# A change to a kernel

A Trainium2 kernel in raw Bass. Each change is traced through the code before it is run; then its result is given, and at the end why.

## The inputs

From the reference program:

~~~python
kernel_name = 'mk_adaln_attn_ffn_d1_seqx_r8_04c0f9'
~~~

The reference program's inputs, by name, type and shape:

~~~text
x: float32 [8, 128, 128]
itok_B_0_63: int32 [8]
condB_zX: float32 [8]
condB_zY: float32 [8]
condB_zR: float32 [8]
L0_cond_W: float32 [64, 128, 128]
L0_cond_b: float32 [64, 128]
L0_attn_Wq: float32 [128, 128]
L0_attn_bq: float32 [128]
L0_attn_Wk: float32 [128, 128]
L0_attn_bk: float32 [128]
L0_attn_Wv: float32 [128, 128]
L0_attn_bv: float32 [128]
L0_attn_Wo: float32 [128, 128]
L0_attn_bo: float32 [128]
L0_attn_Wq_lsr: float32 [16, 8, 32]
L0_attn_Wk_lsr: float32 [16, 8, 32]
L0_ffn_Wg: float32 [128, 8]
L0_ffn_W1: float32 [8, 128, 256]
L0_ffn_W2: float32 [8, 128, 256]
L0_ffn_W3: float32 [8, 256, 128]
~~~

## The kernel

This version passes the check below. Parts that the changes do not touch are left out, as marked.

~~~python
import concourse.bass as bass
from concourse import mybir
from contextlib import ExitStack
def adaln_attention_reaction_moe(
    nc: bass.Bass,
    x: bass.AP,
    category: bass.AP,
    coef_x: bass.AP,
    coef_y: bass.AP,
    coef_r: bass.AP,
    cond_w: bass.AP,
    cond_b: bass.AP,
# ... lines 13 to 27 left out
):
# ... lines 29 to 31 left out
    I32 = mybir.dt.int32
# ... lines 33 to 36 left out
    B, T, D = x.shape
    CATS = cond_w.shape[0]
    H, DH, RANK = wq_lsr.shape
    E, _, HID = w1.shape
    PAIRS = B // 2
    HALF = B // 2
    QR = 4
    QC = H // QR
    SLOTS = 2 * E
    GROUPS = 2 * QR
    PARTS = 3
    STACK = PARTS * PARTS * DH
# ... lines 49 to 52 left out
    with ctx:
        def sb(name, shape, dt=F32):
            return ctx.enter_context(nc.sbuf_tensor(name, shape, dt))
        def pb(name):
            return ctx.enter_context(nc.psum_tensor(name, [128, 512], F32))
# ... lines 58 to 64 stand in the diff
        cond_w_sb = sb("cond_w_sb", [D, B, D])
# ... lines 66 to 74 left out
        w_gate_sb = sb("w_gate_sb", [D, E])
        w12_nat = sb("w12_nat", [D, 2, E, HID])
        w3_sb = sb("w3_sb", [128, E, 2, D])
        ident = sb("ident", [128, 128])
        ident_b = sb("ident_b", [128, 128], BF16)
        causal_b = sb("causal_b", [T, QC, T], BF16)
        head_rows = sb("head_rows", [128, H])
# ... lines 82 to 89 stand in the diff
        wkT = sb("wkT", [D, 128])
# ... lines 91 to 98 left out
        hT = sb("hT", [D, B, T])
# ... lines 100 to 109 stand in the diff
        probs = sb("probs", [T, 2, QC, T])
        row_sum = sb("row_sum", [T, 2, QC, QR])
        inv_sum = sb("inv_sum", [T, 2 * H])
        probsT = sb("probsT", [T, 2, QC, T])
        yT_raw = sb("yT_raw", [128, 2, T])
        y_nat = sb("y_nat", [T, 2, D])
        yT = sb("yT", [128, 2, T])
        x1 = sb("x1", [T, 2, D + 2])
        side_sum = sb("side_sum", [T, 2, D])
        react = sb("react", [T, 2, D])
        react_x = sb("react_x", [T, 2, D])
        du_part = sb("du_part", [T, 2, D])
        du = sb("du", [T, 2, D])
        duT = sb("duT", [D, 2, T])
        duT_hi = sb("duT_hi", [D, 2 * T], F32R)
        duT_lo = sb("duT_lo", [D, 2 * T], F32R)
        logits = sb("logits", [T, 2, E])
        top8 = sb("top8", [T, 2, 8])
        top_i = sb("top_i", [T, 2, 8], U32)
        top_f = sb("top_f", [T, 2, 2])
# ... lines 130 to 135 stand in the diff
        silu_u = sb("silu_u", [128, 2, 2 * T])
# ... lines 137 to 144 stand in the diff
        ps_y = [pb("ps_y0"), pb("ps_y1")]
        ps_m = pb("ps_m")
# ... lines 147 to 163 left out
        c_stencil = sem("c_stencil")
        c_iota = sem("c_iota")
        c_zero = sem("c_zero")
# ... lines 167 to 174 left out
        cast_done = sem("cast_done")
# ... lines 176 to 189 left out
        k_cp = sem("k_cp")
        v_mm = sem("v_mm")
        v_cp = sem("v_cp")
        part_cp = [sem(f"part_cp{a}") for a in range(PARTS)]
        rest_done = sem("rest_done")
        q_out = [sem(f"q_out{p}") for p in range(PAIRS)]
# ... lines 196 to 202 stand in the diff
        exp_done = sem("exp_done")
        pT_done = sem("pT_done")
        pT_cp = sem("pT_cp")
        av_done = sem("av_done")
        yraw_cp = sem("yraw_cp")
        inv_done = sem("inv_done")
        ytr_done = sem("ytr_done")
        ynorm_done = sem("ynorm_done")
        yT_mm = sem("yT_mm")
        yT_cp = sem("yT_cp")
        o_done = sem("o_done")
        x1_done = sem("x1_done")
        x1_edges = sem("x1_edges")
# ... lines 216 to 221 stand in the diff
        du_done = sem("du_done")
        duT_mm = sem("duT_mm")
        duT_cp = sem("duT_cp")
# ... lines 225 to 227 left out
        top_done = sem("top_done")
# ... lines 229 to 234 stand in the diff
        gap_tanh = sem("gap_tanh")
# ... lines 236 to 240 left out
        acc_done = sem("acc_done")
# ... lines 242 to 244 left out
        def _(sp):
            def gather_weights(half):
                for b in range(HALF * half, HALF * half + HALF):
# ... lines 248 to 268 stand in the diff
                  .then_inc(out_done, 16)
            sp.dma_start(cat_row[:, :], category.rearrange("(a b) -> a b", a=1)).then_inc(in_cat, 16)
            sp.dma_start(x_nat[:, 0:HALF, :], x[0:HALF].rearrange("b t d -> t b d")).then_inc(in_x[0], 16)
            sp.wait_ge(in_cat, 16)
# ... lines 273 to 290 stand in the diff
            sp.wait_ge(out_done, 16 * PAIRS + 1)
        @block.gpsimd
        def _(pool):
# ... lines 294 to 298 left out
            pool.memset(ident[:, :], 0.0).then_inc(c_id, 1)
            pool.memset(causal_b[:, :, :], 0.0).then_inc(c_causal, 1)
# ... lines 301 to 307 stand in the diff
            pool.wait_ge(c_heads, 1)
            pool.affine_select(out=head_rows[:, :], in_=head_rows[:, :], compare_op=ALU.is_ge, fill=0.0,
                               base=0, pattern=[[-DH, H]], channel_multiplier=1).then_inc(c_heads, 1)
# ... lines 311 to 320 left out
            pool.affine_select(out=causal_b[:, :, :], in_=causal_b[:, :, :], compare_op=ALU.is_ge, fill=MASKED,
                               base=0, pattern=[[0, QC], [-1, T]], channel_multiplier=1).then_inc(c_causal, 1)
            for n, (first, size, base, value) in enumerate(
                    [(0, T, 0, -2.0), (0, T, 1, 1.0), (0, T, -1, 1.0), (0, 1, -1, 2.0), (T - 1, 1, 2 - T, 2.0)]):
                pool.wait_ge(c_stencil, n + 1)
# ... lines 326 to 361 stand in the diff
                act.dma_start(lsr_nat[:, i, :], w.rearrange("h d r -> (h d) r")).then_inc(in_lsr, 16)
# ... lines 363 to 365 left out
            def exps(p, g):
                G = GROUPS * p + g
# ... lines 368 to 375 stand in the diff
                                                accum_out=row_sum[:, g // QR, c, g % QR:g % QR + 1])
                last.then_inc(exp_done, 1)
            def copy_probsT(p, g):
                G = GROUPS * p + g
                act.wait_ge(pT_done, G + 1)
                if g >= 2 or later(p):
                    act.wait_ge(av_done, G - 1)
                nc.scalar.activation(probsT[:, g % 2, :, :], ps_t[:, :].rearrange("j (c i) -> j c i", c=QC), ACT.Copy)\
# ... lines 384 to 401 stand in the diff
                nc.scalar.activation(tanh_u[:, s % 2, :], ps_uv[s % 2][:, 0:2 * T], ACT.Tanh, scale=0.5)\
# ... lines 403 to 422 left out
            def first_part(p):
                act.wait_ge(q_cp, p // 2 + 1)
                act.wait_ge(k_cp, p // 2 + 1)
                nc.scalar.activation(qk_parts[:, p, 0, :, :], qk_all[:, p, :, :], ACT.Copy).then_inc(part_cp[0], 1)
# ... lines 427 to 433 left out
            nc.scalar.activation(lsrT[:, :, :], ps_s[1][0:RANK, 0:256].rearrange("r (i h) -> r i h", i=2), ACT.Copy)\
                .then_inc(lsr_cp, 1)
# ... lines 436 to 483 stand in the diff
            for s in range(SLOTS):
                tanh_slot(PAIRS - 1, s)
# ... lines 486 to 488 left out
        def _(dve):
            def row_max(p, g):
                dve.wait_ge(s_done, GROUPS * p + g + 1)
                nc.vector.tensor_reduce(neg_max[:, g % 2, :], ps_s[g % 2][:, :].rearrange("i (c j) -> i c j", c=QC),
                                        AX, ALU.max, negate=True).then_inc(max_done, 1)
            def copy_probsT(p, g):
                G = GROUPS * p + g
                dve.wait_ge(pT_done, G + 1)
                if g >= 2 or later(p):
# ... lines 498 to 539 stand in the diff
                    dve.wait_ge(react_done, p)
                nc.vector.tensor_copy(coef_p[:, :, :], coef[:, bass.ds(p, 1), :, :]
                                      .rearrange("t p k b -> t (p k) b")).then_inc(coef_staged, 1)
# ... lines 543 to 551 stand in the diff
                    nc.vector.scalar_tensor_tensor(du_part[:, b, :], side_sum[:, b, :], coef_p[:, 0, b:b + 1],
                                                   react_x[:, b, :], ALU.mult, ALU.add).then_inc(dup_done, 1)
# ... lines 554 to 560 stand in the diff
            def split_duT(p):
                if later(p):
                    dve.wait_ge(uv_done, SLOTS * p)
                dve.wait_ge(duT_cp, p + 1)
                flat = duT[:, :, :].rearrange("d b t -> d (b t)")
                nc.vector.tensor_copy(duT_hi[:, :], flat).then_inc(duh_cp, 1)
                dve.wait_ge(duh_cp, p + 1)
                nc.vector.tensor_tensor(duT_lo[:, :], flat, duT_hi[:, :].bitcast(F32), ALU.subtract)\
# ... lines 569 to 577 stand in the diff
                                        top8[:, :, 1:2], ALU.subtract).then_inc(gap_done, 1)
                for b in range(2):
                    last = nc.vector.max_index(top_i[:, b, :], top8[:, b, :], logits[:, b, :])
                last.then_inc(index_done, 1)
# ... lines 582 to 600 stand in the diff
                                               ps_uv[s % 2][:, 0:2 * T], ALU.add, ALU.mult).then_inc(silu_done, 1)
            def gate_hidden(f, s):
                dve.wait_ge(silu_done, SLOTS * f + s + 1)
# ... lines 604 to 630 left out
            def w1_rest(q):
                dve.wait_ge(hi_done, q + 1)
                nc.vector.tensor_tensor(w12_lo[:, 0, 2 * q:2 * q + 2, :], w12_nat[:, 0, 2 * q:2 * q + 2, :],
                                        w12_hi[:, 0, 2 * q:2 * q + 2, :].bitcast(F32), ALU.subtract)\
                    .then_inc(lo_done, 1)
# ... lines 636 to 638 left out
            nc.vector.tensor_copy(ident_b[:, :], ident[:, :]).then_inc(c_id, 1)
            dve.wait_ge(in_cond_b, 32)
# ... lines 641 to 647 stand in the diff
            dve.wait_ge(proj_tr, 1)
            nc.vector.tensor_copy(proj_wT[:, :, :], ps_s[0][:, 0:384].rearrange("d (i h) -> d i h", i=3))\
# ... lines 650 to 661 left out
            nc.vector.tensor_copy(wkT[:, :], ps_y[1][:, 0:128]).then_inc(wk_cp, 1)
# ... lines 663 to 673 stand in the diff
            def rows(i):
                return coef_rows[:, i, :].rearrange("t (p b) -> t p b", b=2)
            nc.vector.tensor_copy(coef[:, :, 0, :], rows(0)).then_inc(coef_done, 1)
            nc.vector.tensor_copy(coef[:, :, 1, :], rows(1)).then_inc(coef_done, 1)
# ... lines 678 to 749 stand in the diff
            mm = nc.tensor.matmul
# ... lines 751 to 783 left out
            def scores(p, g):
# ... lines 785 to 804 stand in the diff
                pe.wait_ge(exp_done, G + 1)
                if g >= 1 or later(p):
                    pe.wait_ge(pT_cp, G)
                for c in range(QC):
                    last = nc.tensor.transpose(ps_t[:, T * c:T * c + T], probs[:, g % 2, c, :], ident[:, :])
                last.then_inc(pT_done, 1)
# ... lines 811 to 857 stand in the diff
                if s == 0:
                    pe.wait_ge(dul_cp, f + 1)
                if s >= 2:
                    pe.wait_ge(hid_done, SLOTS * f + s - 1)
# ... lines 862 to 869 left out
            def expert_down(f, s):
                e, c = s // 2, s % 2
                pe.wait_ge(hid_done, SLOTS * f + s + 1)
                if c == 0 and e >= 2:
                    pe.wait_ge(acc_done, E * f + e - 1)
                for b in range(2):
                    last = mm(ps_y[e % 2][:, D * b:D * b + D], hidden[:, s % 2, b, :], w3_sb[:, e, c, :],
                              start=c == 0 and b == 0, stop=c == 1, skip_group_check=True)
                last.then_inc(y_done, 1)
# ... lines 879 to 910 left out
# ... lines 911 to 940 stand in the diff
            pe.wait_ge(in_w3, 16)
# ... lines 942 to 973 stand in the diff
            for s in range(SLOTS):
# ... lines 975 to 998 left out
~~~

## The check

Each version is built for the chip and then run in the instruction-level simulator with its race detector on. The run must end, and the outputs must be finite and agree with the reference within bounds. A version can fail by a data race, a semaphore race, a deadlock, NaN or inf, wrong values, a read of memory that it has not written, or a refusal by the build. The simulator fills memory that was never written with NaN and refuses most reads of bytes that still belong to an earlier tile.

## Change 1, to the kernel above

~~~diff
--- before.py
+++ after.py
@@ -58,7 +58,14 @@
         def sem(name):
             return ctx.enter_context(nc.semaphore(name))
         def stack_of(p, i, rows):
-            return stack[rows, i, :, :] if p == 1 else stack_kept[rows, i, max(0, p - 1), :, :]
+            return stack[rows, :, i, :, :] if p == 1 else stack_kept[rows, p - 2, :, i, :, :]
+        def group_at(f, s, ahead):
+            n = (s + 9) // 2
+            if s % 2 == 0 or (n >= GROUPS and not ahead):
+                return None
+            return (f + 1, n) if n < GROUPS else (f + 2, n - GROUPS)
+        def tail_bank(s):
+            return ps_y[((s - 1) // 2 + 1) % 2][:, 2 * T:4 * T]
         def later(p):
             return not isinstance(p, int) or p > 0
         x_nat = sb("x_nat", [T, B, D])
@@ -82,8 +89,8 @@
         stencil = sb("stencil", [T, T])
         part_i = sb("part_i", [CATS, 1], I32)
         part_f = sb("part_f", [CATS, 1])
-        expert_i = sb("expert_i", [T, E], I32)
-        expert_f = sb("expert_f", [T, E])
+        expert_i = sb("expert_i", [T, 4, E], I32)
+        expert_f = sb("expert_f", [T, 4, E])
         proj_wT = sb("proj_wT", [D, 3, 128])
         lsrT = sb("lsrT", [RANK, 2, 128])
         fold = sb("fold", [128, 128])
@@ -100,10 +107,11 @@
         qk_all = sb("qk_all", [128, PAIRS, 2, 2 * T])
         qk_parts = sb("qk_parts", [128, PAIRS, PARTS, 2, 2 * T], BF16)
         qk_rest = sb("qk_rest", [128, 2, 2 * T])
-        stack_kept = sb("stack_kept", [STACK, 2, PAIRS - 1, H, 2 * T], BF16)
+        k_head = sb("k_head", [128, 2, QR, QC, T])
+        stack_kept = sb("stack_kept", [STACK, PAIRS - 2, 2, 2, H, T], BF16)
         v_all = sb("v_all", [T, PAIRS, 2, D])
         xbo_all = sb("xbo_all", [T, PAIRS, 2, D])
-        stack = sb("stack", [STACK, 2, H, 2 * T], BF16)
+        stack = sb("stack", [STACK, 2, 2, H, T], BF16)
         v_pad = sb("v_pad", [T, 2 * QC, 160])
         coef_p = sb("coef_p", [T, 4, 2])
         neg_max = sb("neg_max", [T, 2, QC])
@@ -130,6 +138,7 @@
         gap = sb("gap", [T, 2])
         gap_t = sb("gap_t", [T, 2])
         gate2 = sb("gate2", [T, 2, 2])
+        same = sb("same", [T, 4, E])
         pick = sb("pick", [T, 2, 2, E])
         gates = sb("gates", [T, 2, E])
         tanh_u = sb("tanh_u", [128, 2, 2 * T])
@@ -137,8 +146,8 @@
         hidden = sb("hidden", [128, 2, 2, T])
         acc = sb("acc", [T, 2, D])
         result = sb("result", [T, 2, D])
-        q_trip = nc.dram_tensor("q_trip", [PAIRS, PARTS, DH, H, 2 * T], BF16).ap()
-        k_trip = nc.dram_tensor("k_trip", [PAIRS, 2 * PARTS - 1, DH, H, 2 * T], BF16).ap()
+        q_trip = nc.dram_tensor("q_trip", [PAIRS, PARTS, DH, 2, H, T], BF16).ap()
+        k_trip = nc.dram_tensor("k_trip", [PAIRS, 2 * PARTS - 1, DH, 2, H, T], BF16).ap()
         ps_uv = [pb("ps_uv0"), pb("ps_uv1")]
         ps_s = [pb("ps_s0"), pb("ps_s1")]
         ps_t = pb("ps_t")
@@ -196,7 +205,7 @@
         k_out = [sem(f"k_out{p}") for p in range(PAIRS)]
         q_in = [sem(f"q_in{p}") for p in range(PAIRS)]
         k_in = [sem(f"k_in{p}") for p in range(PAIRS)]
-        stack_in = sem("stack_in")
+        stack_in = [sem("stack_in0"), sem("stack_in1")]
         v_staged = sem("v_staged")
         s_done = sem("s_done")
         max_done = sem("max_done")
@@ -216,6 +225,7 @@
         lap_done = sem("lap_done")
         side_done = sem("side_done")
         coef_staged = sem("coef_staged")
+        k_masked = sem("k_masked")
         react_done = sem("react_done")
         rx_done = sem("rx_done")
         dup_done = sem("dup_done")
@@ -229,6 +239,7 @@
         index_done = sem("index_done")
         index_f = sem("index_f")
         gate2_done = sem("gate2_done")
+        compared = sem("compared")
         picked = sem("picked")
         gates_done = sem("gates_done")
         gap_done = sem("gap_done")
@@ -248,21 +259,27 @@
                     cat = sp.value_load(cat_row[0:1, b:b + 1], min_val=0, max_val=CATS - 1)
                     sp.dma_start(cond_w_sb[:, b, :], cond_w[bass.ds(cat, 1), :, :].rearrange("a d h -> (a d) h"))\
                       .then_inc(in_cond_w[b], 16)
-            def k_through_dram(p):
+            def through_dram(p):
                 for a in range(PARTS):
-                    sp.wait_ge(part_cp[a], p + 1)
+                    sp.wait_ge(part_cp[a], p)
                     for row in ([a, a + PARTS] if a < PARTS - 1 else [a]):
-                        sp.dma_start(k_trip[p, row].rearrange("d h t -> h d t"), qk_parts[:, p, a, 1, :])\
-                          .then_inc(k_out[p], 16)
-                sp.wait_ge(k_out[p], 16 * (2 * PARTS - 1))
+                        for b in range(2):
+                            sp.dma_start(k_trip[p, row, :, b].rearrange("d h t -> h d t"),
+                                         qk_parts[:, p, a, 1, T * b:T * b + T]).then_inc(k_out[p], 16)
+                    for b in range(2):
+                        sp.dma_start(q_trip[p, a, :, b].rearrange("d h t -> h d t"),
+                                     qk_parts[:, p, a, 0, T * b:T * b + T]).then_inc(q_out[p], 16)
+                sp.wait_ge(k_out[p], 16 * 2 * (2 * PARTS - 1))
+                sp.wait_ge(q_out[p], 16 * 2 * PARTS)
                 for g in range(PARTS):
                     rows = slice(PARTS * DH * g, PARTS * DH * (g + 1))
-                    sp.dma_start(stack_of(p, 1, rows),
-                                 k_trip[p, g:g + PARTS].rearrange("a d h t -> (a d) h t")).then_inc(k_in[p], 16)
-            def stage_stack(f):
-                for i in range(2):
-                    sp.dma_start(stack[:, i, :, :], stack_kept[:, i, bass.ds(f + 1, 1), :, :]
-                                 .rearrange("k p h t -> k (p h) t")).then_inc(stack_in, 16)
+                    sp.dma_start(stack_of(p, 1, rows), k_trip[p, g:g + PARTS].rearrange("a d b h t -> (a d) b h t"))\
+                      .then_inc(k_in[p], 16)
+                    sp.dma_start(stack_of(p, 0, rows), q_trip[p].rearrange("a d b h t -> (a d) b h t"))\
+                      .then_inc(q_in[p], 16)
+            def stage_stack(f, b):
+                sp.dma_start(stack[:, b, :, :, :], stack_kept[:, bass.ds(f, 1), b, :, :, :]
+                             .rearrange("k p i h t -> k (p i) h t")).then_inc(stack_in[b], 16)
             def store(f):
                 sp.wait_ge(acc_done, E * f + E)
                 sp.dma_start(out[bass.ds(2 * f, 2)].rearrange("b t d -> t b d"), result[:, :, :])\
@@ -273,18 +290,18 @@
             gather_weights(0)
             sp.dma_start(x_nat[:, HALF:B, :], x[HALF:B].rearrange("b t d -> t b d")).then_inc(in_x[1], 16)
             gather_weights(1)
-            k_through_dram(0)
             for i, w in enumerate((w1, w2)):
                 sp.dma_start(w12_nat[:, i, :, :], w.rearrange("e d h -> d e h")).then_inc(in_w12[i], 16)
             sp.dma_start(w3_sb[:, :, :, :], w3.rearrange("e (c h) d -> h e c d", c=2)).then_inc(in_w3, 16)
             for p in range(1, PAIRS):
-                k_through_dram(p)
+                through_dram(p)
             for p in range(2, PAIRS):
                 sp.wait_ge(k_in[p], 16 * PARTS)
                 sp.wait_ge(q_in[p], 16 * PARTS)
             with sp.Fori(0, PAIRS - 2) as f:
-                sp.wait_ge(s_done, GROUPS * (f + 2))
-                stage_stack(f)
+                for b in range(2):
+                    sp.wait_ge(s_done, GROUPS * f + GROUPS + QR * (b + 1))
+                    stage_stack(f, b)
                 store(f)
             store(PAIRS - 2)
             store(PAIRS - 1)
@@ -301,7 +318,7 @@
             pool.memset(head_rows[:, :], 1.0).then_inc(c_heads, 1)
             pool.memset(stencil[:, :], 0.0).then_inc(c_stencil, 1)
             pool.iota(part_i[:, :], pattern=[[0, 1]], base=0, channel_multiplier=1).then_inc(c_iota, 1)
-            pool.iota(expert_i[:, :], pattern=[[1, E]], base=0, channel_multiplier=0).then_inc(c_iota, 1)
+            pool.iota(expert_i[:, :, :], pattern=[[0, 4], [1, E]], base=0, channel_multiplier=0).then_inc(c_iota, 1)
             pool.wait_ge(c_id, 1)
             pool.affine_select(out=ident[:, :], in_=ident[:, :], compare_op=ALU.not_equal, fill=1.0,
                                base=0, pattern=[[-1, 128]], channel_multiplier=1).then_inc(c_id, 1)
@@ -326,36 +343,67 @@
                 cells = stencil[:, first:first + size]
                 pool.affine_select(out=cells, in_=cells, compare_op=ALU.not_equal, fill=value,
                                    base=base, pattern=[[-1, size]], channel_multiplier=1).then_inc(c_stencil, 1)
-            def q_through_dram(p):
-                for a in range(PARTS):
-                    pool.wait_ge(part_cp[a], p + 1)
-                    pool.dma_start(q_trip[p, a].rearrange("d h t -> h d t"), qk_parts[:, p, a, 0, :])\
-                        .then_inc(q_out[p], 16)
-                pool.wait_ge(q_out[p], 16 * PARTS)
-                for g in range(PARTS):
-                    rows = slice(PARTS * DH * g, PARTS * DH * (g + 1))
-                    pool.dma_start(stack_of(p, 0, rows),
-                                   q_trip[p].rearrange("a d h t -> (a d) h t")).then_inc(q_in[p], 16)
-            def sides(p):
+            def mask_keys(rows):
+                for r in rows:
+                    for c in range(QC):
+                        h = QR * c + r
+                        last = pool.tensor_scalar(k_head[:, :, r, c, :],
+                                                  qk_all[:, 0, 1, :].rearrange("k (b t) -> k b t", b=2),
+                                                  head_rows[:, h:h + 1], None, ALU.mult)
+                    last.then_inc(k_masked, 1)
+            def stage_values(p, b):
+                pool.wait_ge(av_done, GROUPS * p - GROUPS + QR * (b + 1))
+                pool.tensor_copy(
+                    v_pad[:, QC * b:QC * b + QC, :].rearrange("j c (r x) -> j c r x", x=32 + DH)[:, :, :, 0:DH],
+                    v_all[:, bass.ds(p, 1), b, :].rearrange("j p (c r d) -> j (p c) r d", c=QC, r=QR))\
+                    .then_inc(v_staged, 1)
+            def diffusion_terms(p):
                 pool.wait_ge(x1_edges, p + 1)
                 pool.tensor_tensor(side_sum[:, :, :], x1[:, :, 0:D], x1[:, :, 2:D + 2], ALU.add)\
                     .then_inc(side_done, 1)
-            q_through_dram(0)
+                for b in range(2):
+                    last = pool.tensor_scalar(react[:, b, :], x1[:, b, 1:D + 1], coef_p[:, 2, b:b + 1],
+                                              coef_p[:, 3, b:b + 1], ALU.mult, ALU.add)
+                last.then_inc(react_done, 1)
+                pool.wait_ge(react_done, p + 1)
+                pool.tensor_tensor(react_x[:, :, :], react[:, :, :], x1[:, :, 1:D + 1], ALU.mult)\
+                    .then_inc(rx_done, 1)
+            def place_gates(f):
+                if later(f):
+                    pool.wait_ge(acc_done, E * f)
+                pool.wait_ge(gate2_done, 2 * f + 2)
+                pool.wait_ge(compared, f + 1)
+                pool.tensor_tensor(pick[:, :, :, :].rearrange("t b k e -> t (b k) e"), same[:, :, :],
+                                   gate2[:, :, :].rearrange("t b (k a) -> t (b k) a", a=1).to_broadcast([T, 4, E]),
+                                   ALU.mult).then_inc(picked, 1)
+                pool.wait_ge(picked, f + 1)
+                pool.tensor_tensor(gates[:, :, :], pick[:, :, 0, :], pick[:, :, 1, :], ALU.add)\
+                    .then_inc(gates_done, 1)
+            pool.wait_ge(k_cp, 1)
+            mask_keys(range(QR))
             pool.wait_ge(in_rows, 16)
             for half in range(2):
                 pool.wait_ge(in_x[half], 16)
                 for b in range(HALF * half, HALF * half + HALF):
                     last = pool.tensor_tensor(xbo_all[:, b // 2, b % 2, :], x_nat[:, b, :], bo_rows[:, :], ALU.add)
                 last.then_inc(xbo_done, 1)
-            for p in range(1, PAIRS):
-                q_through_dram(p)
             for q in range(QC):
                 pool.wait_ge(hi_done, q + 1)
                 pool.tensor_tensor(w12_lo[:, 1, 2 * q:2 * q + 2, :], w12_nat[:, 1, 2 * q:2 * q + 2, :],
                                    w12_hi[:, 1, 2 * q:2 * q + 2, :].bitcast(F32), ALU.subtract).then_inc(lo_done, 1)
-            sides(0)
-            with pool.Fori(0, PAIRS - 1) as f:
-                sides(f + 1)
+            for b in range(2):
+                stage_values(1, b)
+            diffusion_terms(0)
+            place_gates(0)
+            def body(f, ahead):
+                if ahead:
+                    for b in range(2):
+                        stage_values(f + 2, b)
+                diffusion_terms(f + 1)
+                place_gates(f + 1)
+            with pool.Fori(0, PAIRS - 2) as f:
+                body(f, True)
+            body(PAIRS - 2, False)
         @block.scalar
         def _(act):
             for i, w in enumerate((wq_lsr, wk_lsr)):
@@ -368,8 +416,8 @@
                 act.wait_ge(max_done, G + 1)
                 if g >= 2 or later(p):
                     act.wait_ge(pT_done, G - 1)
-                if g == 0 and later(p):
-                    act.wait_ge(inv_done, p)
+                if g % QR == 0 and later(p):
+                    act.wait_ge(inv_done, 2 * p - 1 + g // QR)
                 for c in range(QC):
                     last = nc.scalar.activation(probs[:, g % 2, c, :], ps_s[g % 2][:, T * c:T * c + T], ACT.Exp,
                                                 bias=neg_max[:, g % 2, c:c + 1],
@@ -384,18 +432,11 @@
                     .then_inc(pT_cp, 1)
             def copy_yT(p):
                 act.wait_ge(yT_mm, p + 1)
-                nc.scalar.activation(yT[:, :, :], ps_m[:, 0:2 * T].rearrange("h (b i) -> h b i", b=2), ACT.Identity,
+                nc.scalar.activation(yT[:, :, :], tail_bank(10).rearrange("h (b i) -> h b i", b=2), ACT.Identity,
                                      bias=cols_in[:, 2:3]).then_inc(yT_cp, 1)
-            def reaction(p):
-                act.wait_ge(x1_done, p + 1)
-                act.wait_ge(coef_staged, p + 1)
-                for b in range(2):
-                    last = nc.scalar.activation(react[:, b, :], x1[:, b, 1:D + 1], ACT.Identity,
-                                                scale=coef_p[:, 2, b:b + 1], bias=coef_p[:, 3, b:b + 1])
-                last.then_inc(react_done, 1)
             def copy_duT(p):
                 act.wait_ge(duT_mm, p + 1)
-                nc.scalar.activation(duT[:, :, :], ps_m[:, 0:2 * T].rearrange("d (b s) -> d b s", b=2), ACT.Copy)\
+                nc.scalar.activation(duT[:, :, :], tail_bank(14).rearrange("d (b s) -> d b s", b=2), ACT.Copy)\
                     .then_inc(duT_cp, 1)
             def tanh_slot(f, s):
                 act.wait_ge(uv_done, SLOTS * f + s + 1)
@@ -436,48 +477,40 @@
             copy_xT(0)
             act.wait_ge(in_cols, 48)
             copy_q(0)
-            first_part(0)
             copy_v(0)
+            first_part(1)
             copy_xT(1)
-            first_part(1)
             copy_q(1)
             copy_v(1)
-            first_part(2)
-            first_part(3)
             for g in range(GROUPS):
                 exps(0, g)
+                if g < 2:
+                    first_part(g + 2)
                 if g >= GROUPS - QC:
                     round_w12(g - GROUPS + QC)
             exps(1, 0)
-            copy_yT(0)
             exps(1, 1)
             copy_probsT(1, 0)
-            reaction(0)
+            copy_yT(0)
+            exps(1, 2)
+            copy_probsT(1, 1)
+            exps(1, 3)
+            copy_probsT(1, 2)
             copy_duT(0)
-            copy_probsT(1, 1)
-            exps(1, 2)
-            copy_probsT(1, 2)
-            exps(1, 3)
             copy_probsT(1, 3)
             def body(f, ahead):
                 for s in range(SLOTS):
-                    if 2 <= s <= QR + 1:
-                        copy_probsT(f + 1, QR + s - 2)
-                    if ahead and s >= SLOTS - QR:
-                        copy_probsT(f + 2, s - SLOTS + QR)
+                    if s == 11:
+                        copy_yT(f + 1)
+                    if s == 15:
+                        copy_duT(f + 1)
                     tanh_slot(f, s)
-                    if s < QR:
-                        exps(f + 1, QR + s)
-                    if ahead and 10 <= s < 10 + QR:
-                        exps(f + 2, s - 10)
                     if s == 0:
                         tanh_gap(f)
-                    if s == 7:
-                        copy_yT(f + 1)
-                    if s == 8:
-                        reaction(f + 1)
-                    if s == 11:
-                        copy_duT(f + 1)
+                    if group_at(f, s - 1, ahead):
+                        exps(*group_at(f, s - 1, ahead))
+                    if group_at(f, s - 2, ahead):
+                        copy_probsT(*group_at(f, s - 2, ahead))
             with act.Fori(0, PAIRS - 2) as f:
                 body(f, True)
             body(PAIRS - 2, False)
@@ -498,42 +531,40 @@
                     dve.wait_ge(av_done, G - 1)
                 nc.vector.tensor_copy(probsT[:, g % 2, :, :], ps_t[:, :].rearrange("j (c i) -> j c i", c=QC))\
                     .then_inc(pT_cp, 1)
-            def stage_values(p):
-                if later(p):
-                    dve.wait_ge(av_done, GROUPS * p)
+            def stage_first_values():
                 nc.vector.tensor_copy(
                     v_pad[:, :, :].rearrange("j n (r x) -> j n r x", r=QR)[:, :, :, 0:DH],
-                    v_all[:, bass.ds(p, 1), :, :].rearrange("j p b (c r d) -> j (p b c) r d", c=QC, r=QR))\
-                    .then_inc(v_staged, 1)
+                    v_all[:, 0, :, :].rearrange("j b (c r d) -> j (b c) r d", c=QC, r=QR)).then_inc(v_staged, 2)
             def other_parts(p):
-                dve.wait_ge(part_cp[0], p + 1)
-                if p:
-                    dve.wait_ge(part_cp[2], p)
+                dve.wait_ge(part_cp[0], p)
+                if p > 1:
+                    dve.wait_ge(part_cp[2], p - 1)
                 nc.vector.tensor_tensor(qk_rest[:, :, :], qk_all[:, p, :, :], qk_parts[:, p, 0, :, :], ALU.subtract)\
                     .then_inc(rest_done, 1)
-                dve.wait_ge(rest_done, p + 1)
+                dve.wait_ge(rest_done, p)
                 nc.vector.tensor_copy(qk_parts[:, p, 1, :, :], qk_rest[:, :, :]).then_inc(part_cp[1], 1)
-                dve.wait_ge(part_cp[1], p + 1)
+                dve.wait_ge(part_cp[1], p)
                 nc.vector.tensor_tensor(qk_parts[:, p, 2, :, :], qk_rest[:, :, :], qk_parts[:, p, 1, :, :],
                                         ALU.subtract).then_inc(part_cp[2], 1)
-            def copy_yraw(p, b):
-                dve.wait_ge(av_done, GROUPS * p + QR * (b + 1))
-                nc.vector.tensor_copy(yT_raw[:, b, :], ps_m[:, T * b:T * b + T]).then_inc(yraw_cp, 1)
-            def invert_sums(p):
-                dve.wait_ge(exp_done, GROUPS * (p + 1))
-                nc.vector.reciprocal(inv_sum[:, :], row_sum[:, :, :, :].rearrange("i b c r -> i (b c r)"))\
+            def copy_yraw(p):
+                dve.wait_ge(av_done, GROUPS * p + GROUPS)
+                nc.vector.tensor_copy(yT_raw[:, :, :], ps_m[:, 0:2 * T].rearrange("h (b i) -> h b i", b=2))\
+                    .then_inc(yraw_cp, 1)
+            def invert_sums(p, b):
+                dve.wait_ge(exp_done, GROUPS * p + QR * (b + 1))
+                nc.vector.reciprocal(inv_sum[:, H * b:H * b + H], row_sum[:, b, :, :].rearrange("i c r -> i (c r)"))\
                     .then_inc(inv_done, 1)
             def norm_y(p):
                 dve.wait_ge(ytr_done, p + 1)
-                dve.wait_ge(inv_done, p + 1)
+                dve.wait_ge(inv_done, 2 * p + 2)
                 nc.vector.tensor_tensor(
                     y_nat[:, :, :].rearrange("i b (h d) -> i (b h) d", h=H),
-                    ps_m[:, 0:2 * D].rearrange("i (n d) -> i n d", d=DH),
+                    tail_bank(9).rearrange("i (n d) -> i n d", d=DH),
                     inv_sum[:, :].rearrange("i (n a) -> i n a", a=1).to_broadcast([T, 2 * H, DH]),
                     ALU.mult).then_inc(ynorm_done, 1)
             def first_residual(p):
                 dve.wait_ge(o_done, p + 1)
-                nc.vector.tensor_tensor(x1[:, :, 1:D + 1], ps_m[:, 0:2 * D].rearrange("t (b d) -> t b d", b=2),
+                nc.vector.tensor_tensor(x1[:, :, 1:D + 1], tail_bank(11).rearrange("t (b d) -> t b d", b=2),
                                         xbo_all[:, bass.ds(p, 1), :, :].rearrange("t p b d -> t (p b) d"),
                                         ALU.add).then_inc(x1_done, 1)
                 if later(p):
@@ -543,9 +574,6 @@
                 dve.wait_ge(x1_done, p + 1)
                 nc.vector.tensor_copy(x1[:, :, 0:D + 2:D + 1], x1[:, :, 2:D:D - 3]).then_inc(x1_edges, 1)
             def diffuse(p):
-                dve.wait_ge(react_done, p + 1)
-                nc.vector.tensor_tensor(react_x[:, :, :], react[:, :, :], x1[:, :, 1:D + 1], ALU.mult)\
-                    .then_inc(rx_done, 1)
                 dve.wait_ge(side_done, p + 1)
                 dve.wait_ge(rx_done, p + 1)
                 for b in range(2):
@@ -554,7 +582,7 @@
                 dve.wait_ge(lap_done, p + 1)
                 for b in range(2):
                     dve.wait_ge(dup_done, 2 * p + b + 1)
-                    last = nc.vector.scalar_tensor_tensor(du[:, b, :], ps_m[:, D * b:D * b + D],
+                    last = nc.vector.scalar_tensor_tensor(du[:, b, :], tail_bank(12)[:, D * b:D * b + D],
                                                           coef_p[:, 1, b:b + 1], du_part[:, b, :],
                                                           ALU.mult, ALU.add)
                 last.then_inc(du_done, 1)
@@ -569,9 +597,9 @@
                     .then_inc(dul_cp, 1)
             def rank_experts(f):
                 dve.wait_ge(lg_mm, f + 1)
-                nc.vector.tensor_copy(logits[:, :, :], ps_m[:, 0:2 * E].rearrange("t (b e) -> t b e", b=2))
-                for b in range(2):
-                    last = nc.vector.max(top8[:, b, :], ps_m[:, E * b:E * b + E])
+                nc.vector.tensor_copy(logits[:, :, :], tail_bank(15)[:, 0:2 * E].rearrange("t (b e) -> t b e", b=2))
+                for b in range(2):
+                    last = nc.vector.max(top8[:, b, :], tail_bank(15)[:, E * b:E * b + E])
                 last.then_inc(top_done, 1)
                 dve.wait_ge(top_done, f + 1)
                 nc.vector.tensor_tensor(gap[:, :].rearrange("t (b a) -> t b a", a=1), top8[:, :, 0:1],
@@ -582,19 +610,14 @@
                 dve.wait_ge(index_done, f + 1)
                 nc.vector.tensor_copy(top_f[:, :, :], top_i[:, :, 0:2]).then_inc(index_f, 1)
             def weigh_experts(f):
+                dve.wait_ge(index_f, f + 1)
+                nc.vector.tensor_tensor(same[:, :, :], expert_f[:, :, :],
+                                        top_f[:, :, :].rearrange("t b (k a) -> t (b k) a", a=1)
+                                        .to_broadcast([T, 4, E]), ALU.is_equal).then_inc(compared, 1)
                 dve.wait_ge(gap_tanh, f + 1)
                 for k, sign in enumerate((0.25, -0.25)):
                     nc.vector.tensor_scalar(gate2[:, :, k:k + 1], gap_t[:, :].rearrange("t (b a) -> t b a", a=1),
                                             sign, 0.25, ALU.mult, ALU.add).then_inc(gate2_done, 1)
-                dve.wait_ge(index_f, f + 1)
-                dve.wait_ge(gate2_done, 2 * f + 2)
-                for b in range(2):
-                    for k in range(2):
-                        nc.vector.tensor_scalar(pick[:, k, b, :], expert_f[:, :], top_f[:, b, k:k + 1],
-                                                gate2[:, b, k:k + 1], ALU.is_equal, ALU.mult).then_inc(picked, 1)
-                dve.wait_ge(picked, 4 * f + 4)
-                nc.vector.tensor_tensor(gates[:, :, :], pick[:, 0, :, :], pick[:, 1, :, :], ALU.add)\
-                    .then_inc(gates_done, 1)
             def silu(f, s):
                 dve.wait_ge(tanh_done, SLOTS * f + s + 1)
                 nc.vector.scalar_tensor_tensor(silu_u[:, s % 2, :], tanh_u[:, s % 2, :], 1.0,
@@ -641,7 +664,7 @@
             dve.wait_ge(c_iota, 2)
             nc.vector.tensor_copy(cat_f[:, :], cat_i[:, :]).then_inc(cast_done, 1)
             nc.vector.tensor_copy(part_f[:, :], part_i[:, :]).then_inc(cast_done, 1)
-            nc.vector.tensor_copy(expert_f[:, :], expert_i[:, :]).then_inc(cast_done, 1)
+            nc.vector.tensor_copy(expert_f[:, :, :], expert_i[:, :, :]).then_inc(cast_done, 1)
             dve.wait_ge(cast_done, 3)
             nc.vector.tensor_scalar(onehot[:, :], cat_f[:, :], part_f[:, 0:1], None, ALU.is_equal)\
                 .then_inc(onehot_done, 1)
@@ -663,11 +686,10 @@
             nc.vector.tensor_copy(bk_fold[:, :], ps_y[1][:, 128:129]).then_inc(wk_cp, 1)
             dve.wait_ge(wk_cp, 2)
             bias_k(0)
-            other_parts(0)
+            dve.wait_ge(c_zero, 1)
+            dve.wait_ge(v_cp, 1)
+            stage_first_values()
             bias_h(1)
-            dve.wait_ge(v_cp, 1)
-            dve.wait_ge(c_zero, 1)
-            stage_values(0)
             other_parts(1)
             bias_k(1)
             dve.wait_ge(in_coef, 48)
@@ -678,72 +700,71 @@
             nc.vector.tensor_scalar(coef[:, :, 2, :], rows(2), -1.0, None, ALU.mult).then_inc(coef_done, 1)
             nc.vector.scalar_tensor_tensor(coef[:, :, 3, :], rows(0), -2.0, rows(2), ALU.mult, ALU.add)\
                 .then_inc(coef_done, 1)
-            fill = {1: [lambda: other_parts(2)], 2: [lambda: other_parts(3)], 4: [lambda: w1_rest(0)],
-                    5: [lambda: w1_rest(1), lambda: copy_yraw(0, 0)], 6: [lambda: w1_rest(2)], 7: [lambda: w1_rest(3)]}
+            fill = {0: lambda: other_parts(2), 1: lambda: other_parts(3), 4: lambda: w1_rest(0),
+                    5: lambda: w1_rest(1), 6: lambda: w1_rest(2), 7: lambda: w1_rest(3)}
             for g in range(GROUPS):
                 row_max(0, g)
                 if g >= 1:
                     copy_probsT(0, g - 1)
-                for step in fill.get(g, []):
-                    step()
+                if g == QR:
+                    invert_sums(0, 0)
+                if g in fill:
+                    fill[g]()
+            row_max(1, 0)
             copy_probsT(0, GROUPS - 1)
-            invert_sums(0)
-            row_max(1, 0)
-            copy_yraw(0, 1)
-            dve.wait_ge(v_cp, 2)
-            stage_values(1)
+            invert_sums(0, 1)
+            row_max(1, 1)
+            copy_yraw(0)
             norm_y(0)
-            row_max(1, 1)
+            row_max(1, 2)
             dve.wait_ge(xbo_done, 2)
             dve.wait_ge(coef_done, 4)
             first_residual(0)
+            row_max(1, 3)
             diffuse(0)
-            row_max(1, 2)
+            invert_sums(1, 0)
+            row_max(1, 4)
             split_duT(0)
-            row_max(1, 3)
-            copy_yraw(1, 0)
             def body(f, ahead):
                 for s in range(SLOTS):
+                    if s >= 3 and s % 2 == 1:
+                        add_expert(f, (s - 3) // 2)
+                    if s >= 2 and s % 2 == 0 and group_at(f, s - 1, ahead):
+                        row_max(*group_at(f, s - 1, ahead))
+                    if s == 8:
+                        invert_sums(f + 1, 1)
+                    if s == 9:
+                        copy_yraw(f + 1)
+                    if s == 10:
+                        norm_y(f + 1)
+                    if s == 12:
+                        first_residual(f + 1)
+                    if s == 14:
+                        diffuse(f + 1)
+                    if s == SLOTS - 1:
+                        split_duT(f + 1)
                     silu(f, s)
-                    if s < QR:
-                        row_max(f + 1, QR + s)
-                    if ahead and 10 <= s < 10 + QR:
-                        row_max(f + 2, s - 10)
                     gate_hidden(f, s)
                     if s == 0:
                         rank_experts(f)
                     if s == 1:
                         weigh_experts(f)
-                    if s >= 2 and s % 2 == 0:
-                        add_expert(f, s // 2 - 1)
-                    if s == 5:
-                        copy_yraw(f + 1, 1)
-                        invert_sums(f + 1)
-                    if s == 6:
-                        norm_y(f + 1)
-                        if ahead:
-                            stage_values(f + 2)
-                    if s == 8:
-                        first_residual(f + 1)
-                    if s == 9:
-                        diffuse(f + 1)
-                    if s == SLOTS - 1:
-                        split_duT(f + 1)
-                        if ahead:
-                            copy_yraw(f + 2, 0)
+                if ahead:
+                    invert_sums(f + 2, 0)
+                    row_max(f + 2, QR)
                 add_expert(f, E - 1)
             with dve.Fori(0, PAIRS - 2) as f:
                 body(f, True)
             body(PAIRS - 2, False)
             for s in range(SLOTS):
+                if s >= 3 and s % 2 == 1:
+                    add_expert(PAIRS - 1, (s - 3) // 2)
                 silu(PAIRS - 1, s)
                 gate_hidden(PAIRS - 1, s)
                 if s == 0:
                     rank_experts(PAIRS - 1)
                 if s == 1:
                     weigh_experts(PAIRS - 1)
-                if s >= 2 and s % 2 == 0:
-                    add_expert(PAIRS - 1, s // 2 - 1)
             add_expert(PAIRS - 1, E - 1)
         @block.tensor
         def _(pe):
@@ -785,20 +806,25 @@
                 G = GROUPS * p + g
                 b, r = g // QR, g % QR
                 first_pair = isinstance(p, int) and p == 0
-                if g == 0:
-                    if isinstance(p, int) and p < 2:
-                        pe.wait_ge(q_in[p], 16 * PARTS)
-                        pe.wait_ge(k_in[p], 16 * PARTS)
-                    else:
-                        pe.wait_ge(stack_in, 32 * (p - 1))
+                if first_pair:
+                    pe.wait_ge(k_masked, r + 1)
+                elif isinstance(p, int) and p == 1:
+                    if g == 0:
+                        pe.wait_ge(q_in[1], 16 * PARTS)
+                        pe.wait_ge(k_in[1], 16 * PARTS)
+                elif r == 0:
+                    pe.wait_ge(stack_in[b], 16 * (p - 1))
                 if g >= 2 or later(p):
                     pe.wait_ge(exp_done, G - 1)
                 mm(ps_s[g % 2][:, :], ident_b[:, :], causal_b[:, :, :], start=True, stop=False, skip_group_check=True)
-                for c in range(QC):
-                    h = QR * c + r
-                    q, k = (stack_kept[:, i, 0, h, T * b:T * b + T] if first_pair else stack[:, i, h, T * b:T * b + T]
-                            for i in range(2))
-                    last = mm(ps_s[g % 2][:, T * c:T * c + T], q, k, start=False, stop=True, skip_group_check=True)
+                if first_pair:
+                    last = mm(ps_s[g % 2][:, :], qk_all[:, 0, 0, T * b:T * b + T], k_head[:, b, r, :, :],
+                              start=False, stop=True, skip_group_check=True)
+                else:
+                    for c in range(QC):
+                        h = QR * c + r
+                        last = mm(ps_s[g % 2][:, T * c:T * c + T], stack[:, b, 0, h, :], stack[:, b, 1, h, :],
+                                  start=False, stop=True, skip_group_check=True)
                 last.then_inc(s_done, 1)
             def transpose_probs(p, g):
                 G = GROUPS * p + g
@@ -811,47 +837,41 @@
             def weigh_values(p, g):
                 b, r = g // QR, g % QR
                 pe.wait_ge(pT_cp, GROUPS * p + g + 1)
-                if g == 0:
-                    pe.wait_ge(v_staged, p + 1)
-                    if later(p):
-                        pe.wait_ge(duT_cp, p)
-                if g == QR:
-                    pe.wait_ge(yraw_cp, 2 * p + 1)
-                    if later(p):
-                        pe.wait_ge(top_done, p)
+                if r == 0:
+                    pe.wait_ge(v_staged, 2 * p + b + 1)
+                if g == 0 and later(p):
+                    pe.wait_ge(yraw_cp, p)
                 for c in range(QC):
                     last = mm(ps_m[32 * c:32 * c + 32, T * b:T * b + T], v_pad[:, QC * b + c, 32 * r:32 * r + 32],
                               probsT[:, g % 2, c, :], start=r == 0, stop=r == QR - 1)
                 last.then_inc(av_done, 1)
             def transpose_y(p):
-                pe.wait_ge(yraw_cp, 2 * p + 2)
-                for b in range(2):
-                    last = nc.tensor.transpose(ps_m[:, D * b:D * b + D], yT_raw[:, b, :], ident[:, :])
+                pe.wait_ge(yraw_cp, p + 1)
+                for b in range(2):
+                    last = nc.tensor.transpose(tail_bank(9)[:, D * b:D * b + D], yT_raw[:, b, :], ident[:, :])
                 last.then_inc(ytr_done, 1)
             def transpose_y_back(p):
                 pe.wait_ge(ynorm_done, p + 1)
                 for b in range(2):
-                    last = nc.tensor.transpose(ps_m[:, T * b:T * b + T], y_nat[:, b, :], ident[:, :])
+                    last = nc.tensor.transpose(tail_bank(10)[:, T * b:T * b + T], y_nat[:, b, :], ident[:, :])
                 last.then_inc(yT_mm, 1)
             def project_out(p):
                 pe.wait_ge(yT_cp, p + 1)
                 for b in range(2):
-                    last = mm(ps_m[:, D * b:D * b + D], yT[:, b, :], proj_wT[:, 2, :], start=True, stop=True)
+                    last = mm(tail_bank(11)[:, D * b:D * b + D], yT[:, b, :], proj_wT[:, 2, :], start=True, stop=True)
                 last.then_inc(o_done, 1)
             def laplace_tokens(p):
                 pe.wait_ge(x1_done, p + 1)
-                mm(ps_m[:, 0:2 * D], stencil[:, :], x1[:, :, 1:D + 1], start=True, stop=True).then_inc(lap_done, 1)
+                mm(tail_bank(12), stencil[:, :], x1[:, :, 1:D + 1], start=True, stop=True).then_inc(lap_done, 1)
             def transpose_du(p):
                 pe.wait_ge(du_done, p + 1)
                 for b in range(2):
-                    last = nc.tensor.transpose(ps_m[:, T * b:T * b + T], du[:, b, :], ident[:, :])
+                    last = nc.tensor.transpose(tail_bank(14)[:, T * b:T * b + T], du[:, b, :], ident[:, :])
                 last.then_inc(duT_mm, 1)
-            def score_experts(p, ahead=True):
+            def score_experts(p):
                 pe.wait_ge(duT_cp, p + 1)
-                if ahead:
-                    pe.wait_ge(yraw_cp, 2 * p + 3)
-                for b in range(2):
-                    last = mm(ps_m[:, E * b:E * b + E], duT[:, b, :], w_gate_sb[:, :], start=True, stop=True)
+                for b in range(2):
+                    last = mm(tail_bank(15)[:, E * b:E * b + E], duT[:, b, :], w_gate_sb[:, :], start=True, stop=True)
                 last.then_inc(lg_mm, 1)
             def expert_up(f, s):
                 e, c = s // 2, s % 2
@@ -911,30 +931,29 @@
             project_k(1)
             project_v(1)
             for g in range(GROUPS + 2):
-                if g < GROUPS:
-                    scores(0, g)
+                if g <= GROUPS:
+                    scores(g // GROUPS, g % GROUPS)
                 if 1 <= g <= GROUPS:
                     transpose_probs(0, g - 1)
                 if g >= 2:
                     weigh_values(0, g - 2)
-            scores(1, 0)
+            scores(1, 1)
+            transpose_probs(1, 0)
             transpose_y(0)
-            transpose_probs(1, 0)
+            weigh_values(1, 0)
             transpose_y_back(0)
-            scores(1, 1)
+            scores(1, 2)
+            transpose_probs(1, 1)
             project_out(0)
-            transpose_probs(1, 1)
-            pe.wait_ge(c_stencil, 6)
-            laplace_tokens(0)
-            transpose_du(0)
-            scores(1, 2)
-            weigh_values(1, 0)
             weigh_values(1, 1)
             scores(1, 3)
             transpose_probs(1, 2)
+            pe.wait_ge(c_stencil, 6)
+            laplace_tokens(0)
             weigh_values(1, 2)
+            scores(1, 4)
             transpose_probs(1, 3)
-            weigh_values(1, 3)
+            transpose_du(0)
             pe.wait_ge(in_gate, 16)
             score_experts(0)
             pe.wait_ge(lo_done, 2 * QC)
@@ -942,32 +961,28 @@
             def body(f, ahead):
                 for s in range(SLOTS):
                     expert_up(f, s)
-                    if s < QR:
-                        scores(f + 1, QR + s)
-                    if ahead and 10 <= s < 10 + QR:
-                        scores(f + 2, s - 10)
-                    if s >= 1:
+                    if group_at(f, s - 2, ahead):
+                        transpose_probs(*group_at(f, s - 2, ahead))
+                    if group_at(f, s - 3, ahead):
+                        weigh_values(*group_at(f, s - 3, ahead))
+                    if s >= 1 and s < SLOTS - 1:
                         expert_down(f, s - 1)
-                    if 1 <= s <= QR:
-                        transpose_probs(f + 1, QR + s - 1)
-                    if ahead and 11 <= s < 11 + QR:
-                        transpose_probs(f + 2, s - 11)
-                    if 2 <= s <= QR + 1:
-                        weigh_values(f + 1, QR + s - 2)
-                    if ahead and 12 <= s < 12 + QR:
-                        weigh_values(f + 2, s - 12)
-                    if s == 6:
+                    if s == 9:
                         transpose_y(f + 1)
-                    if s == 7:
+                    if s == 10:
                         transpose_y_back(f + 1)
-                    if s == 8:
+                    if s == 11:
                         project_out(f + 1)
-                    if s == 9:
+                    if s == 12:
                         laplace_tokens(f + 1)
-                    if s == 11:
+                    if s == 14:
                         transpose_du(f + 1)
+                    if s == SLOTS - 1:
+                        expert_down(f, s - 1)
+                        score_experts(f + 1)
+                    if group_at(f, s, ahead):
+                        scores(*group_at(f, s, ahead))
                 expert_down(f, SLOTS - 1)
-                score_experts(f + 1, ahead)
             with pe.Fori(0, PAIRS - 2) as f:
                 body(f, True)
             body(PAIRS - 2, False)
~~~

### Trace

1. Hunks in order.
 - Helpers: `stack_of` gets a new layout. `group_at` and `tail_bank` are new; `tail_bank` names columns 2T:4T of `ps_y[0]` or `ps_y[1]`.
 - Buffers: `expert_i`/`expert_f` are widened, `k_head` and `same` are added, `stack_kept` is cut to PAIRS-2, and `q_trip`/`k_trip` are split by b.
 - Semaphores: `stack_in` becomes two, and `k_masked` and `compared` are new.
 - SP: `through_dram` covers pairs 1 and up, and staging is per b.
 - Pool: takes `mask_keys`, `stage_values`, the reaction terms and `place_gates`.
 - ACT: new order, `reaction` gone, `copy_yT`/`copy_duT` read `tail_bank`.
 - DVE: `invert_sums` per b, `copy_yraw` once per pair, tail reads from `ps_y`, new slot order.
 - PE: pair 0 scores use fp32 `k_head`; the tail goes to `tail_bank`; new slot order.

2. Sizes. `STACK = PARTS * PARTS * DH`, 160 = 4·(32+DH) and 4T = 512 columns fit T = D = 128, DH = 8, H = 16, QC = 4, GROUPS = 8, SLOTS = 16. `first_part(1)` to `first_part(3)` give PAIRS = 4. `stack_kept` shrinks from 2·3·16·256·2 = 49152 to 32768 bytes; `k_head` adds 2·4·4·128·4 = 16384. Growth is almost nothing.

3. `group_at`. s = -3, -1, 1, 3, 5, 7, 9, 11, 13, 15 give (f+1,3), (f+1,4), (f+1,5), 6, 7, (f+2,0), 1, 2, 3, (f+2,4). PE scores at s=1 give (f+1,5); the prologue ended at `scores(1, 4)`. Transposes at s=1 give (f+1,4) after prologue (1,3). Values at s=0 give (f+1,3) after (1,2). ACT exps at s=0 give (f+1,4) after (1,3), and copies at s=1 give (f+1,4). DVE `row_max` at s=2 gives (f+1,5), and the loop's end gives (f+2,4). With `ahead` false, groups 4 to 7 of pair 3 finish at s=8. Counts close.

4. Stack. `part_cp[0]` counts 1 for pair 1, matching `sp.wait_ge(part_cp[a], p)`. `k_out` gets 5·2·16 = 160, the value waited for; `q_out` gets 96. Trip f=0, b=0 waits `s_done` for 12 (pair 1, groups 0 to 3), then overwrites `stack[:, 0]`; b=1 waits for 16. PE waits for `16 * (p - 1)` = 16 for pair 2. Each half has its own semaphore and the next fill follows its readers. Closed.

5. Pool. `stage_first_values` adds 2 to `v_staged`; `stage_values(1, 0)` waits `av_done` for 4 and makes it 3, which `weigh_values(1,0)` awaits. Is the dropped `v_cp` wait for pair 2 missed? `av_done` depends on `exp_done`, from ACT instructions behind `copy_v(1)`, and the Trainium skill's ScalarE queue is strict FIFO. Closed. `coef_p` is written by DVE before the `x1_edges` copy on a strict FIFO queue, and its rewrite waits for `react_done`. `pick` is [t,b,k,e] and `same` is filled in the same (b k) order. For pair 0, the lines between `project_q` and `scores` are partly left out, so `q_cp` seen by PE cannot be checked here.

6. `row_sum`. For p=1, g=0 the wait is `inv_done` 1 and for g=4 it is 2; inversions run (0,0), (0,1), (1,0), (1,1). `norm_y(0)` waits for 2 and precedes `invert_sums(1, 0)`. In the loop `exps(f+2,0)` at s=8 waits for 2f+3, reached at the end of the previous trip. Closed.

7. Accumulation bits in `ps_y`. A tail matmul with start clears the bits of the whole 2 KiB bank, so it must not fall inside an open expert group. s=9: slot 8 opens e=4 in bank 0, tail 9 uses bank 1. s=10: bank 1, e=4 closes in bank 0. s=11: e=5 opens bank 1, tails 11 and 12 use bank 0. s=14: e=6 in bank 0, tail in bank 1. s=15: e=7 opens bank 1, tail in bank 0. No group loses its partial sum.

8. Are the banks also safe between engines? The prologue's `score_experts(0)` writes `tail_bank(15)` = `ps_y[0][:, 256:272]`. DVE at f=0, s=0 runs `silu`, `gate_hidden(f, s)`, then `rank_experts(f)`, whose copy and two `max` read that bank. PE at s=1 runs `expert_down(f, 0)`, writing `ps_y[0][:, 0:256]`. Its wait is `hid_done` for SLOTS·f+1, raised by `gate_hidden(0, 0)`, before the DVE read; the `acc_done` wait starts only at e=2. `expert_up(0, 1)` has only s == 0 and s≥2 waits visible, and `transpose_probs(1, 4)` waits for `exp_done` and `pT_cp`. None of these follows `top_done`. A PE write and a DVE read of one bank and the same partitions are therefore unordered; their columns are disjoint.

9. Does disjointness clear it? The Trainium skill's PSUM page says any two engines in the same bank and quadrant collide, disjoint columns included, and asks for ordering by bank. The removed code kept that rule: `weigh_values` at g == QR waited for `yraw_cp` and `top_done` although it wrote T:2T and the readers used 0:T and 0:16. The new code has no such wait for `ps_y`.

10. More of the same. At s=11 ACT runs `copy_yT` on bank 1 after `tanh_slot(f, 10)`, while `expert_down(f, 10)` writes bank 1 once `hid_done` covers slot 10; nothing includes `yT_cp`. At s=11 `project_out` writes bank 0 after `yT_cp`, while DVE `add_expert(f, 4)`, at the head of its s=11, reads bank 0 (e=4 went to `ps_y[0]`); `yT_cp` does not cover it. At s=14 `diffuse` reads bank 0 while `expert_down(f, 13)` needs only `hid_done` from before it.

11. Counter-cases: at s=9 `transpose_y` waits for `yraw_cp`, raised after `add_expert(f, 3)`, so bank 1 is ordered. At s=12 `first_residual` precedes `silu(f, 12)`, so `expert_down(f, 12)` follows it. The guard holds in some slots only.

12. Deadlock. PE s=9 needs DVE `copy_yraw` at s=9, which needs PE values at s=8. DVE s=10 needs PE s=9; PE s=10 needs DVE s=10; ACT s=11 needs PE s=10; DVE s=12 needs PE s=11; DVE s=14 needs PE s=12 and Pool; ACT s=15 needs PE s=14; DVE s=15 needs `expert_up` 15. No cycle.

13. Weighing. Values, counts and space hold up. What stays open is the sharing of the `ps_y` banks: first met at pair 0, slot 0, `rank_experts` against `expert_down(0, 0)`. If the detector goes by bank, it is reported on that first occasion; if it goes by bytes alone, the version would pass. The bank rule and the dropped kind of wait make a bank conflict the likelier result.

Verdict before the run: it fails with a data race (chance of passing: 40 in 100).

### Result

The version failed with a data race.

~~~text
PsumBankConflict: PSUM bank conflict (core 0): PE WRITE(ps_y1) and the earlier Activation READ(ps_y1) both use PSUM bank 6, partitions 0-31, and nothing orders them: the earlier instruction is Activation instruction #115 and engine PE is only synchronized with Activation instructions through #114.
Prior Instruction I-727 : ACT Activation wait:S[yT_mm]>=R[Activation_tmp_688] out=[dt.float32@yT_set:[[256, 128], [1, 256]]] in=[dt.float32@ps_y1_set+256:[[512, 128], [1, 256]], dt.float32@cols_in_set+2:[[3, 128], [1, 1]], 1, 0] func=ActivationFunctionType.Identity  update:S[yT_cp]++1
Current Instruction I-2130 :  PE Matmult wait:S[acc_done]>=R[PE_tmp_2127] out=[dt.float32@ps_y1_set:[[512, 128], [1, 128]]] in=[dt.float32@w3_sb_set+1280:[[2048, 128], [1, 128]], dt.float32@hidden_set:[[512, 128], [1, 128]]] start_tensor_calc=True stop_tensor_calc=False tile_size=(128, 128) tile_position=(0, 0) 
~~~

## Trying a fix

Step 10 holds: `Activation instruction #115` is `copy_yT`, and PE's `w3_sb_set+1280` is e=5, c=0, hence `expert_down(f, 10)`. Every `ps_y` handover needs a wait, including `down(14)`, `project_out`, `score_experts` and the last `rank_experts`. `diffuse` must move ahead of `down(12)`'s wait, avoiding a cycle through `row_max`.

~~~diff
--- before.py
+++ after.py
@@ -740,5 +740,5 @@
                     if s == 12:
                         first_residual(f + 1)
-                    if s == 14:
+                    if s == 13:
                         diffuse(f + 1)
                     if s == SLOTS - 1:
@@ -857,4 +857,6 @@
                 last.then_inc(yT_mm, 1)
             def project_out(p):
+                if later(p):
+                    pe.wait_ge(acc_done, E * p - 3)
                 pe.wait_ge(yT_cp, p + 1)
                 for b in range(2):
@@ -870,4 +872,6 @@
                 last.then_inc(duT_mm, 1)
             def score_experts(p):
+                if later(p):
+                    pe.wait_ge(acc_done, E * p - 1)
                 pe.wait_ge(duT_cp, p + 1)
                 for b in range(2):
@@ -889,4 +893,6 @@
                 last.then_inc(uv_done, 1)
             def expert_down(f, s):
+                if s == 0:
+                    pe.wait_ge(top_done, f + 1)
                 e, c = s // 2, s % 2
                 pe.wait_ge(hid_done, SLOTS * f + s + 1)
@@ -966,4 +972,8 @@
                     if group_at(f, s - 3, ahead):
                         weigh_values(*group_at(f, s - 3, ahead))
+                    if s == 11:
+                        pe.wait_ge(yT_cp, f + 2)
+                    if s == 13:
+                        pe.wait_ge(du_done, f + 2)
                     if s >= 1 and s < SLOTS - 1:
                         expert_down(f, s - 1)
@@ -979,4 +989,5 @@
                         transpose_du(f + 1)
                     if s == SLOTS - 1:
+                        pe.wait_ge(duT_cp, f + 2)
                         expert_down(f, s - 1)
                         score_experts(f + 1)
~~~

Each write to `ps_y` now follows the last read of its bank by ACT or DVE. `acc_done` reaches E·p-3 after expert 4 and E·p-1 after expert 6, both before the next accumulations can start. `diffuse` at s=13 needs only PE and Pool work from s=12, so the `du_done` wait closes no cycle. The added waits leave memory unchanged. Left-out bodies, or a second fault that the first one hid, remain the main risk; a pass is likely. Chance of passing: 82 in 100.

The patched version passed the check.

The run confirms that the added waits satisfy the detector; the chip was not tried, and no hunk was tested alone. The patch cures the fault: the overlap that it takes away, `expert_down(f, 10)` beside `copy_yT`, was the fault itself. Expert 5 can open before `acc_done` reaches E·p-3, and expert 7 before it reaches E·p-1; "before the next accumulations can start" holds only for the next ones in bank 0. Issuing `project_out` ahead of `expert_down(f, 10)` would order the reported pair too; that was not run.

## Why change 1 failed

The deciding rule, in the message and in the Trainium skill's PSUM page, is that two engines may not use one bank and quadrant unordered, even at disjoint columns. Before the change the tail lived in `ps_m`, with waits on `yraw_cp`, `duT_cp` and `top_done`, so the `ps_y` stream needed no wait for tail readers. A run on the chip would go wrong if the accesses overlap: that page measured `PSUM_COLLISION` and wrong data for such readers.

The trace in hindsight. Step 10 reached the reported pair: "nothing includes `yT_cp`".

Step 8 is false in "None of these follows `top_done`". `transpose_probs(1, 4)` waits for `exps(1, 4)`, which ACT issues after `tanh_gap(0)`; that body is left out but likely waits on `gap_done`, which follows `top_done`. Step 8's "therefore unordered" and step 13's "first met at pair 0, slot 0" fall with it: the first report is slot 10, e=5, and the earlier slot 0 write drew none. In the last pair no groups are left to transpose, so there the `top_done` wait of the patched version likely has work to do; PE's lines for that pair are left out.

Step 10's other two pairs, at s=11 and s=14 on `ps_y[0]`, were not run to a report; the patched version orders both. Its list is short: `expert_down(f, 12)` against `diffuse` in `body(PAIRS - 2, False)`, `expert_down(f, 14)` against `copy_duT`, and `score_experts` against `add_expert(f, 6)` lacked a visible wait too. The result settles step 9's question: disjoint columns do not clear a bank.

To carry over. When a change moves scratch results into unused columns of a PSUM bank that another matmul stream fills, check that every two accesses by different engines to one bank and 32-partition quadrant are ordered, whichever columns they use. Follow waits through other engines' queues before calling a pair unordered.
